# A change to a kernel

A Trainium2 kernel in raw Bass. Each change is traced through the code before it is run; then its result is given, and at the end why.

## The inputs

From the reference program:

~~~python
kernel_name = 'mk_metaformer_d1_conv_nhwc512_r4_12a823'
~~~

The reference program's inputs, by name, type and shape:

~~~text
x: float32 [2, 16, 64, 128]
L0_conv_ln_s_g: float32 [4, 128]
L0_conv_ln_s_b: float32 [4, 128]
L0_conv_w_qkv_s: float32 [4, 128, 384]
L0_conv_w_out_s: float32 [4, 128, 128]
L0_conv_b_out_s: float32 [4, 128]
L0_conv_ln_t_g: float32 [4, 128]
L0_conv_ln_t_b: float32 [4, 128]
L0_conv_w_qkv_t: float32 [4, 128, 384]
L0_conv_w_out_t: float32 [4, 128, 128]
L0_conv_b_out_t: float32 [4, 128]
L0_conv_ln_f_g: float32 [4, 128]
L0_conv_ln_f_b: float32 [4, 128]
L0_ffn_Wr: float32 [128, 8]
L0_ffn_W1: float32 [8, 128, 512]
L0_ffn_W2: float32 [8, 512, 128]
~~~

## The kernel

This version passes the check below. Parts that the changes do not touch are left out, as marked.

~~~python
from contextlib import ExitStack
import concourse.bass as bass
from concourse import mybir
ALU = mybir.AluOpType
ACT = mybir.ActivationFunctionType
F32 = mybir.dt.float32
BF16 = mybir.dt.bfloat16
AX_X = mybir.AxisListType.X
P = 128
BATCH, TIME, PATCH = 2, 16, 64
TOKENS = BATCH * TIME * PATCH
CHUNKS = TOKENS // P
HC = CHUNKS // BATCH
HT = TOKENS // BATCH
DEPTH, HEADS, DH = 4, 8, 16
PAIRS = HEADS // 2
BANK = 512
VW = DH + 1
EXPERTS, FF = 8, 512
FC = FF // P
CONV_EPS, NORM_EPS = 1e-6, 1e-5
SCALE = DH ** -0.5
WQ, WK, WQS, WKS, WV, WO, GAMMA, BETA, WCOLS = 0, 128, 256, 384, 512, 640, 768, 769, 770
class Branch:
    def __init__(self, name, block, groups):
        self.name = name
        self.block = block
        self.blocks = P // block
        self.parts = P // block
        self.groups = groups
        self.group_chunks = HC // groups
SPATIAL = Branch("s", 64, 2)
TEMPORAL = Branch("t", 32, 1)
S, T, C, F, E = "s", "t", "c", "f", "e"
def layer_steps(n):
    before = [("mix", n - 1, T, 1, 0), ("out", n - 1, T, 1, 0), ("stats", n - 1, F, 1, 0)] if n else []
    ended = [("normal", n - 1, F, 1, 0)] if n else []
    after = [("stats", n + 1, S, 0, 0)] if n + 1 < DEPTH else []
    onward = [("normal", n + 1, S, 0, 0), ("turn", n + 1, S, 0, 0), ("values", n + 1, S, 0, 0),
              ("project", n + 1, S, 0, 0)] if n + 1 < DEPTH else []
    return [
        ("score", n, S, 0, 0), *before, ("bias", n, S, 0, 0), ("score", n, S, 0, 1), ("mix", n, S, 0, 0),
        *ended, ("stats", n, S, 1, 0), ("mix", n, S, 0, 1), ("normal", n, S, 1, 0), ("bias", n, S, 1, 0),
        ("out", n, S, 0, 0), ("stats", n, T, 0, 0), ("turn", n, S, 1, 0), ("values", n, S, 1, 0),
        ("project", n, S, 1, 0), ("normal", n, T, 0, 0), ("bias", n, F, 0, 0),
        ("score", n, S, 1, 0), ("turn", n, T, 0, 0), ("values", n, T, 0, 0), ("project", n, T, 0, 0),
        ("score", n, S, 1, 1), ("mix", n, S, 1, 0), ("score", n, T, 0, 0), ("mix", n, S, 1, 1),
        ("out", n, S, 1, 0), ("stats", n, T, 1, 0), ("mix", n, T, 0, 0), ("normal", n, T, 1, 0),
        ("bias", n, F, 1, 0), ("out", n, T, 0, 0), ("stats", n, F, 0, 0), ("turn", n, T, 1, 0),
        ("values", n, T, 1, 0), ("project", n, T, 1, 0), ("normal", n, F, 0, 0), *after,
        ("score", n, T, 1, 0), *onward,
    ]
def all_steps():
    last = DEPTH - 1
    steps = [("stats", 0, C, 0, 0), ("stats", 0, C, 1, 0), ("normal", 0, C, 0, 0), ("stats", 0, S, 0, 0),
             ("normal", 0, C, 1, 0), ("normal", 0, S, 0, 0), ("turn", 0, S, 0, 0), ("values", 0, S, 0, 0),
             ("project", 0, S, 0, 0)]
    for n in range(DEPTH):
        steps += layer_steps(n)
    steps += [("stats", last, E, 0, 0), ("mix", last, T, 1, 0), ("normal", last, E, 0, 0), ("out", last, T, 1, 0),
              ("stats", last, F, 1, 0), ("turn", last, E, 0, 0), ("normal", last, F, 1, 0), ("stats", last, E, 1, 0),
              ("normal", last, E, 1, 0), ("turn", last, E, 1, 0)]
    return steps
USES = {"project": (8, 0, 0, 0), "values": (0, 0, 0, 2), "score": (0, 1, 0, 0), "turn": (0, 0, 2, 0),
        "out": (0, 0, 2, 2)}
class Step:
    def __init__(self, key, nth, used):
        self.step, self.layer, self.kind, self.half, self.group = key
        self.nth = nth
        self.proj, self.scores, self.turns, self.smalls = used
def numbered():
    used, seen, out = [0, 0, 0, 0], {}, {}
    for key in all_steps():
        step, kind = key[0], key[2]
        out[key] = Step(key, seen.get(step, 0), used)
        seen[step] = seen.get(step, 0) + 1
        takes = (0, 0, 4, 2 if kind == S else 4) if step == "mix" else USES.get(step, (0, 0, 0, 0))
        used = [a + b for a, b in zip(used, takes)]
    return out
STEPS = numbered()
PLAN = list(STEPS.values())
BRANCH = {S: SPATIAL, T: TEMPORAL}
def count_before(step, kinds, q):
    return sum(p.step == step and p.kind in kinds for p in PLAN[:PLAN.index(q)])
def metaformer(nc, x, w_s, w_t, vec_in, rope_s, rope_t, headmask, ident_in, pairmask,
               router, w1, w2, out):
    ctx = ExitStack()
    with ctx:
        def sb(name, shape, dt=F32):
            return ctx.enter_context(nc.sbuf_tensor(name, shape, dt))
        def sem(name):
            return ctx.enter_context(nc.semaphore(name))
        x_in = sb("x_in", [P, CHUNKS, P])
# ... lines 94 to 98 left out
        xnT = sb("xnT", [P, TOKENS])
# ... lines 100 to 107 left out
        prob = sb("prob", [P, 2, PAIRS, 4, P])
        probT = sb("probT", [P, 2, 4, PAIRS, P])
# ... lines 110 to 121 left out
        stats = sb("stats", [P, HC, 6])
# ... lines 123 to 137 left out
        before = sb("before", [P, EXPERTS, EXPERTS])
        rank = sb("rank", [P, CHUNKS, EXPERTS])
        score = ctx.enter_context(nc.psum_tensor("score", [P, 4, BANK], F32))
        turn = ctx.enter_context(nc.psum_tensor("turn", [P, 2, BANK], F32))
        small = ctx.enter_context(nc.psum_tensor("small", [P, 2, BANK], F32))
# ... lines 143 to 149 left out
        turn_full = sem("turn_full")
        turn_free = [sem(f"turn_free{i}") for i in range(2)]
        small_full = sem("small_full")
        small_free = [sem(f"small_free{i}") for i in range(2)]
        proj_full = sem("proj_full")
# ... lines 155 to 160 left out
        prob_ready = sem("prob_ready")
        den_ready = sem("den_ready")
# ... lines 163 to 184 left out
        EXPERT_SEMS = [*w_loaded, h_full, h_free, y_full, y_free]
        def turn_end(eng):
            eng.drain().then_inc(arrived, 1)
            eng.wait_ge(go, 1)
            eng.drain().then_inc(left, 1)
        def turn_clear(sp, sems, engines):
            sp.wait_ge(arrived, engines)
            sp.drain()
            for s in (*sems, arrived):
                sp.sem_clear(s)
            sp.drain().then_inc(go, 1)
            sp.wait_ge(left, engines)
            sp.drain()
            sp.sem_clear(go)
            sp.sem_clear(left)
            sp.drain()
        def wait_read(eng, frees, use):
            eng.wait_ge(frees[use % 2], use // 2 + 1)
        def half_of(t, half):
            return t[:, half * HC:(half + 1) * HC, :]
        def flat(ap):
            return ap.rearrange("p c n -> p (c n)")
        block = ctx.enter_context(nc.Block())
        @block.sync
        def _(sp):
# ... lines 210 to 215 left out
            for n in range(DEPTH):
# ... lines 217 to 219 left out
                if n:
                    sp.wait_ge(small_full, STEPS["out", n - 1, T, 1, 0].smalls + 2)
                sp.dma_start(wt[:, :], w_t[n]).then_inc(wt_loaded, 16)
                if n + 1 < DEPTH:
                    sp.wait_ge(small_full, STEPS["out", n, S, 1, 0].smalls + 2)
                    sp.dma_start(ws[:, :], w_s[n + 1]).then_inc(ws_loaded, 16)
            sp.wait_ge(score_full, STEPS["score", DEPTH - 1, T, 1, 0].scores + 1)
            with sp.Fori(0, EXPERTS // 2) as pair:
                for s in range(2):
# ... lines 229 to 238 left out
        def _(pool):
# ... lines 240 to 243 left out
            for q in PLAN:
                if q.step == "stats":
                    pool.wait_ge(var_ready, q.nth + 1)
                    nc.gpsimd.tensor_tensor(rstd[:, q.nth % 4, :], veps[:, q.nth % 4, :], mhalf[:, :],
                                            ALU.pow).then_inc(rstd_ready, 1)
# ... lines 249 to 275 left out
        def _(act):
            act.wait_ge(loaded, 16 * 7)
            act.wait_ge(ready, 9)
            for q in PLAN:
                if q.step == "turn":
                    if q.kind == T:
                        act.wait_ge(wt_loaded, 16 * (q.layer + 1))
                    elif q.kind == S and q.layer:
                        act.wait_ge(ws_loaded, 16 * q.layer)
                    for t in range(2):
                        u = q.turns + t
                        act.wait_ge(turn_full, u + 1)
                        src = turn[:, u % 2, :]
                        dst = xnT[:, q.half * HT + t * BANK:q.half * HT + (t + 1) * BANK]
                        if q.kind == E:
                            nc.scalar.activation(dst, src, ACT.Copy).then_inc(turn_free[u % 2], 1)
                            continue
                        w = ws if q.kind == S else wt
# ... lines 294 to 297 left out
                        nc.scalar.activation(dst, src, ACT.Identity, bias=w[:, BETA:BETA + 1],
                                             scale=w[:, GAMMA:GAMMA + 1]).then_inc(turn_free[u % 2], 1)
                elif q.step == "values":
                    br = BRANCH[q.kind]
                    v = v_s if q.kind == S else v_t
                    for t in range(2):
                        u = q.smalls + t
                        act.wait_ge(small_full, u + 1)
                        b0 = q.half * 16 + t * 8
                        for i in range(br.parts):
                            rows = slice(i * br.block, (i + 1) * br.block)
                            src = small[rows, u % 2, :].rearrange("p (u g d) -> p u g d", u=8, d=DH)
                            last = nc.scalar.activation(v[rows, b0:b0 + 8, :, i * VW:i * VW + DH], src, ACT.Copy)
                        last.then_inc(small_free[u % 2], 1)
                elif q.step == "project":
                    for t in range(2):
                        tile = q.proj // 4 + t
                        cols = slice(q.half * HT + t * BANK, q.half * HT + (t + 1) * BANK)
                        act.wait_ge(rope_sum, 2 * tile + 2)
                        for e in range(2):
                            last = nc.scalar.activation(kE[:, e, cols], kR[:, tile % 2, :], ACT.Copy, scale=hmask[:, e:e + 1])
                        last.then_inc(key_ready, 1)
                elif q.step == "score":
                    i = q.scores
                    for h in range(2):
                        act.wait_ge(score_free, 2 * i + h + 1)
                        p = prob[:, i % 2, :, 2 * h:2 * h + 2, :].rearrange("p g k n -> p g (k n)")
                        nc.scalar.activation(p, p, ACT.Exp, scale=SCALE).then_inc(prob_ready, 1)
                elif q.step == "mix":
                    for k in range(0, 4, 2):
                        u = q.turns + k
                        act.wait_ge(turn_full, u + 1)
                        nc.scalar.activation(flat(probT[:, q.nth % 2, k, :, :]), turn[:, u % 2, :],
                                             ACT.Copy).then_inc(turn_free[u % 2], 1)
                elif q.step == "out":
                    for t in range(2):
                        u = q.turns + t
                        act.wait_ge(turn_full, u + 1)
                        src = turn[:, u % 2, :]
                        dst = oT[:, q.half * HT + t * BANK:q.half * HT + (t + 1) * BANK]
                        if q.kind == T:
                            src = src.rearrange("d (p t) -> d t p", t=TIME)
                            dst = oT[:, q.half * HT:(q.half + 1) * HT].rearrange("d (t p) -> d t p", p=PATCH)[
                                :, :, t * 32:(t + 1) * 32]
                        nc.scalar.activation(dst, src, ACT.Copy).then_inc(turn_free[u % 2], 1)
            act.wait_ge(lg_sub, 1)
            nc.scalar.activation(prb[:, :, :], lg[:, :, :], ACT.Exp).then_inc(lg_exp, 1)
            with act.Fori(0, EXPERTS // 2):
                for n in range(8):
                    if n >= 2:
                        act.wait_ge(y_full, n - 1)
                    for c in range(FC):
                        act.wait_ge(h_full, n * FC + c + 1)
                        nc.scalar.activation(hid[:, n % 2, c, :], score[:, c, :], ACT.Gelu).then_inc(h_free, 1)
                turn_end(act)
        @block.tensor
        def _(pe):
            pe.wait_ge(loaded, 16 * 7)
            def turned(srcs, u):
                if u >= 2:
                    wait_read(pe, turn_free, u - 2)
                for j, src in enumerate(srcs):
                    last = nc.tensor.transpose(turn[:, u % 2, j * P:(j + 1) * P], src, ident[:, :])
                last.then_inc(turn_full, 1)
            def small_bank(u):
                if u >= 2:
                    wait_read(pe, small_free, u - 2)
                return small[:, u % 2, :]
            for q in PLAN:
                br = BRANCH.get(q.kind)
                w = ws if q.kind == S else wt
                n = br.block if br else 0
                if q.step == "turn":
                    normal = STEPS["normal", q.layer, q.kind, q.half, 0]
                    for t in range(2):
                        pe.wait_ge(nrm_ready, 2 * normal.nth + t + 1)
                        c0 = q.half * HC + 4 * t
                        turned([x_nrm[:, c, :] for c in range(c0, c0 + 4)], q.turns + t)
                elif q.step == "values":
                    turn_step = STEPS["turn", q.layer, q.kind, q.half, 0]
                    for t in range(2):
                        wait_read(pe, turn_free, turn_step.turns + t)
                    for t in range(2):
                        bank = small_bank(q.smalls + t)
                        for v in range(8):
                            b = q.half * 16 + t * 8 + v
                            for i in range(br.parts):
                                if q.kind == S:
                                    tok = b * n
                                else:
                                    tok = (2 * (b // 4) + i // 2) * P + (b % 4) * n
                                h = i % 2
                                last = nc.tensor.matmul(bank[i * n:(i + 1) * n, v * 64:(v + 1) * 64], xnT[:, tok:tok + n],
                                                        w[:, WV + 64 * h:WV + 64 * h + 64], start=True, stop=True)
                        last.then_inc(small_full, 1)
                elif q.step == "project":
                    if q.scores:
                        pe.wait_ge(score_free, 2 * q.scores)
                    for t in range(2):
                        cols = xnT[:, q.half * HT + t * BANK:q.half * HT + (t + 1) * BANK]
                        for j, off in enumerate((WQ, WQS, WK, WKS)):
                            i = q.proj + 4 * t + j
                            if i >= 4:
                                pe.wait_ge(proj_free, i - 3)
                            nc.tensor.matmul(score[:, j, :], w[:, off:off + P], cols, start=True,
                                             stop=True).then_inc(proj_full, 1)
                elif q.step == "score":
                    proj = STEPS["project", q.layer, q.kind, q.half, 0]
                    pe.wait_ge(rope_sum, proj.proj // 2 + 4)
                    pe.wait_ge(key_ready, proj.proj // 4 + 2)
                    pe.wait_ge(proj_free, q.proj)
                    if q.scores:
                        pe.wait_ge(score_free, 2 * q.scores)
                    if q.kind == T:
                        for g in range(PAIRS):
                            nc.tensor.matmul(score[:, g, :], pmask[:, 0:P], pmask[:, P:P + BANK], start=True, stop=False,
                                             skip_group_check=True)
                    for c in range(br.group_chunks):
                        chunk = q.half * HC + q.group * br.group_chunks + c
                        for b in range(br.blocks):
                            tok = chunk * P + b * n
                            for g in range(PAIRS):
                                rows = slice(32 * g, 32 * g + 32)
                                last = nc.tensor.matmul(
                                    score[b * n:(b + 1) * n, g, c * 2 * n:(c + 1) * 2 * n], qT[rows, tok:tok + n],
                                    kE[rows, :, tok:tok + n], start=q.kind == S, stop=True,
                                    skip_group_check=q.kind == T, tile_position=(32 * g, b * n))
                    last.then_inc(score_full, 1)
                elif q.step == "mix":
                    group = STEPS["score", q.layer, q.kind, q.half, q.group]
                    values = STEPS["values", q.layer, q.kind, q.half, 0]
                    i = group.scores
                    v = v_s if q.kind == S else v_t
                    def turned_prob(k):
                        if k % 2 == 0:
                            pe.wait_ge(prob_ready, 2 * i + k // 2 + 1)
                        turned([prob[:, i % 2, g, k, :] for g in range(PAIRS)], q.turns + k)
                    def weighted(k):
                        wait_read(pe, turn_free, q.turns + k)
                        if q.kind == S:
                            unit, first, full = q.smalls + k // 2, k % 2 == 0, k % 2 == 1
                            blk0 = (q.half * HC + q.group * 4 + k) * 2
                        else:
                            unit, first, full = q.smalls + k, True, True
                            blk0 = q.half * 16 + k * 4
                        bank = small_bank(unit) if first else small[:, unit % 2, :]
                        if k == 0:
                            wait_read(pe, small_free, values.smalls)
                            wait_read(pe, small_free, values.smalls + 1)
                        cols = bank[:, 0:16 * VW].rearrange("p (c g w) -> p c g w", c=2, g=PAIRS)
                        if q.kind == S:
                            cols = cols[:, k % 2:k % 2 + 1, :, :]
                        for b in range(br.blocks):
                            for g in range(PAIRS):
                                last = nc.tensor.matmul(
                                    cols[b * n:(b + 1) * n, :, g, :],
                                    probT[:, q.nth % 2, k, g, b * n:(b + 1) * n], v[:, blk0 + b, g, :], start=True, stop=True)
                        if full:
                            last.then_inc(small_full, 1)
                    turned_prob(0)
                    turned_prob(1)
                    weighted(0)
                    turned_prob(2)
                    weighted(1)
                    turned_prob(3)
                    weighted(2)
                    weighted(3)
                elif q.step == "out":
                    mix = STEPS["mix", q.layer, q.kind, q.half, br.groups - 1]
                    units = 2 if q.kind == S else 4
                    for z in range(units - 2, units):
                        wait_read(pe, small_free, mix.smalls + z)
                    for t in range(2):
                        turned([o_nrm[:, q.half * 4 + c // 2, (c % 2) * P:(c % 2 + 1) * P] for c in range(4 * t, 4 * t + 4)],
                               q.turns + t)
                    for t in range(2):
                        if q.kind == T:
                            wait_read(pe, turn_free, q.turns + 1)
                        wait_read(pe, turn_free, q.turns + t)
                        bank = small_bank(q.smalls + t)
                        for j in range(4):
                            c = q.half * HC + 4 * t + j
                            last = nc.tensor.matmul(bank[:, j * P:(j + 1) * P], oT[:, c * P:(c + 1) * P], w[:, WO:WO + P],
                                                    start=True, stop=True)
                        last.then_inc(small_full, 1)
            def wait_features(half):
                q = STEPS["turn", DEPTH - 1, E, half, 0]
                wait_read(pe, turn_free, q.turns)
                wait_read(pe, turn_free, q.turns + 1)
            wait_features(0)
            wait_features(1)
            for z in range(2):
                wait_read(pe, small_free, STEPS["out", DEPTH - 1, T, 1, 0].smalls + z)
            for c in range(CHUNKS):
                last = nc.tensor.matmul(small[:, 0, c * EXPERTS:(c + 1) * EXPERTS], xnT[:, c * P:(c + 1) * P], rt[:, :],
                                        start=True, stop=True)
            last.then_inc(lg_ready, 1)
            pe.wait_ge(score_free, 2 * (STEPS["score", DEPTH - 1, T, 1, 0].scores + 1))
            pe.wait_ge(lg_sub, 1)
            with pe.Fori(0, EXPERTS // 2):
                def second(n):
                    if n >= 2:
                        pe.wait_ge(y_free, n - 1)
                    for j in range(4):
                        for c in range(FC):
                            if j == 0:
                                pe.wait_ge(h_free, n * FC + c + 1)
                            last = nc.tensor.matmul(small[:, n % 2, j * P:(j + 1) * P], hid[:, n % 2, c, j * P:(j + 1) * P],
                                                    w2_sb[:, n // 4, c, :], start=c == 0, stop=c == FC - 1)
                    last.then_inc(y_full, 1)
                for n in range(8):
                    pe.wait_ge(w_loaded[n // 4], 32)
                    for c in range(FC):
                        if n >= 1:
                            pe.wait_ge(h_free, (n - 1) * FC + c + 1)
                        nc.tensor.matmul(score[:, c, :], w1_sb[:, n // 4, c * P:(c + 1) * P],
                                         xnT[:, (n % 4) * BANK:(n % 4 + 1) * BANK], start=True, stop=True).then_inc(h_full, 1)
                    if n >= 1:
                        second(n - 1)
# ... lines 517 to 519 left out
        def _(dve):
            dve.wait_ge(ready, 3)
            for br, v in ((SPATIAL, v_s), (TEMPORAL, v_t)):
                for i in range(br.parts):
                    nc.vector.memset(v[i * br.block:(i + 1) * br.block, :, :, i * VW + DH:(i + 1) * VW], 1.0).then_inc(ready, 1)
            dve.wait_ge(loaded, 16 * 7)
            moments = 0
            finals = 0
            for q in PLAN:
                if q.step == "stats":
# ... lines 530 to 537 left out
                    for c in range(HC):
                        nc.vector.bn_stats(stats[:, c, :], src[:, q.half * HC + c, :]).then_inc(stat_done, 1)
                    moments += HC
                    dve.wait_ge(stat_done, moments)
                    for c in range(HC):
                        nc.vector.bn_aggr(mv[:, slot, c, :], stats[:, c, :]).then_inc(stat_done, 1)
                    moments += HC
                    dve.wait_ge(stat_done, moments)
                    eps = CONV_EPS if q.kind == C else NORM_EPS
                    nc.vector.tensor_scalar(veps[:, slot, :], mv[:, slot, :, 1], eps, None, ALU.add).then_inc(var_ready, 1)
                elif q.step == "normal":
# ... lines 549 to 551 left out
                    dst = {C: x_res, F: x_nrm}.get(q.kind, x_nrm)
                    dve.wait_ge(rstd_ready, stat.nth + 1)
                    for c in range(HC):
                        k = q.half * HC + c
                        last = nc.vector.tensor_scalar(dst[:, k, :], src[:, k, :], mv[:, slot, c, 0:1],
                                                       rstd[:, slot, c:c + 1], ALU.subtract, ALU.mult)
                        if c % 4 == 3:
                            last.then_inc(nrm_ready, 1)
                    if q.kind == C:
                        dve.wait_ge(nrm_ready, 2 * q.nth + 2)
                        dve.sem_inc(res_ready, 1)
                    if q.kind == F:
                        dve.wait_ge(nrm_ready, 2 * q.nth + 2)
                        scaled = half_of(x_nrm, q.half)
                        nc.vector.tensor_tensor(scaled, scaled, vec[:, q.layer % 2, 2:3, :].broadcast_to([P, HC, P]),
                                                ALU.mult).then_inc(fin_step, 1)
                        finals += 1
                        dve.wait_ge(fin_step, finals)
                        dve.wait_ge(bias_ready, STEPS["bias", q.layer, F, q.half, 0].nth + 1)
                        nc.vector.tensor_tensor(half_of(x_res, q.half), scaled, half_of(x_bias, q.half),
                                                ALU.add).then_inc(res_ready, 1)
                        dve.wait_ge(res_ready, 2 + 2 * q.layer + q.half + 1)
                elif q.step == "project":
                    table, length = (cs_s, PATCH) if q.kind == S else (cs_t, TIME)
                    for j in range(8):
                        i = q.proj + j
                        r = i // 2
                        dst = (rope1 if i % 2 == 0 else rope2)[:, r % 4, :]
                        if r >= 4:
                            dve.wait_ge(rope_sum, r - 3)
                        dve.wait_ge(proj_full, i + 1)
                        nc.vector.tensor_tensor(
                            dst.rearrange("p (s n) -> p s n", n=length),
                            score[:, i % 4, :].rearrange("p (s n) -> p s n", n=length),
                            table[:, i % 2, None, :].broadcast_to([P, BANK // length, length]), ALU.mult).then_inc(proj_free, 1)
                elif q.step == "score":
                    i = q.scores
                    block_len = BRANCH[q.kind].block
                    rows = 4 * BANK // block_len
                    dve.wait_ge(score_full, i + 1)
                    nc.vector.tensor_reduce(top[:, i % 2, 0:rows],
                                            score[:, :, :].rearrange("p g (r n) -> p (g r) n", n=block_len),
                                            AX_X, ALU.max).then_inc(top_ready, 1)
                    dve.wait_ge(top_ready, i + 1)
                    per = BANK // block_len
                    for h in range(2):
                        tops = top[:, i % 2, 0:rows].rearrange("p (g r) -> p g r", g=PAIRS)[:, :, h * per // 2:(h + 1) * per // 2]
                        nc.vector.tensor_tensor(
                            prob[:, i % 2, :, 2 * h:2 * h + 2, :].rearrange("p g k (r n) -> p g (k r) n", n=block_len),
                            score[:, :, h * 256:(h + 1) * 256].rearrange("p g (r n) -> p g r n", n=block_len),
                            tops[:, :, :, None].broadcast_to([P, PAIRS, per // 2, block_len]),
                            ALU.subtract).then_inc(score_free, 1)
                elif q.step == "mix":
                    def copied(k):
                        u = q.turns + k
                        dve.wait_ge(turn_full, u + 1)
                        nc.vector.tensor_copy(flat(probT[:, q.nth % 2, k, :, :]), turn[:, u % 2, :]).then_inc(turn_free[u % 2], 1)
                    def divided(z):
                        u = q.smalls + z
                        done = sum(2 if p.kind == S else 4 for p in PLAN[:PLAN.index(q)] if p.step == "mix")
                        dve.wait_ge(small_full, u + 1)
                        src = small[:, u % 2, 0:16 * VW].rearrange("p (h d) -> p h d", d=VW)
                        nc.vector.reciprocal(den[:, u % 2, :], src[:, :, DH]).then_inc(den_ready, 1)
                        dve.wait_ge(den_ready, done + z + 1)
                        nc.vector.tensor_tensor(o_nrm[:, q.half * 4 + q.group * 2 + z, :].rearrange("p (h d) -> p h d", d=DH),
                                                src[:, :, 0:DH], den[:, u % 2, :, None].broadcast_to([P, 16, DH]),
                                                ALU.mult).then_inc(small_free[u % 2], 1)
                    copied(1)
                    if q.kind == T:
                        divided(0)
                        divided(1)
                        copied(3)
                        divided(2)
                        divided(3)
                    else:
                        copied(3)
                        divided(0)
                        divided(1)
                elif q.step == "out" and q.kind == S:
                    dve.wait_ge(bias_ready, STEPS["bias", q.layer, S, q.half, 0].nth + 1)
                    dve.wait_ge(both_ready, q.layer + 1)
                    for t in range(2):
                        u = q.smalls + t
                        c0 = q.half * HC + 4 * t
                        dve.wait_ge(small_full, u + 1)
                        src = small[:, u % 2, :].rearrange("p (c n) -> p c n", n=P)
                        nc.vector.tensor_tensor(x_mid[:, c0:c0 + 4, :], src, x_bias[:, c0:c0 + 4, :], ALU.add).then_inc(mid_ready, 1)
                        nc.vector.tensor_tensor(x_sum[:, c0:c0 + 4, :], src, b_both[:, None, :].broadcast_to([P, 4, P]),
                                                ALU.add).then_inc(small_free[u % 2], 1)
                    dve.wait_ge(mid_ready, 2 * (2 * q.layer + q.half + 1))
                elif q.step == "out":
                    for t in range(2):
                        u = q.smalls + t
                        c0 = q.half * HC + 4 * t
                        dve.wait_ge(small_full, u + 1)
                        z = flat(x_sum[:, c0:c0 + 4, :])
                        nc.vector.tensor_tensor(z, small[:, u % 2, :], z, ALU.add).then_inc(small_free[u % 2], 1)
                    for t in range(2):
                        wait_read(dve, small_free, q.smalls + t)
            chain = [0]
            def link(ins):
                chain[0] += 1
                ins.then_inc(route, 1)
                dve.wait_ge(route, chain[0])
            link(nc.vector.memset(before[:, :, :], 0.0))
            for e in range(1, EXPERTS):
                last = nc.vector.memset(before[:, e, 0:e], 1.0)
                last.then_inc(route, 1)
                chain[0] += 1
            dve.wait_ge(route, chain[0])
# ... lines 662 to 680 left out
            with dve.Fori(0, EXPERTS // 2) as pair:
                for n in range(8):
                    dve.wait_ge(y_full, n + 1)
                    for j in range(4):
                        c = (n % 4) * 4 + j
                        last = nc.vector.scalar_tensor_tensor(
                            out=x_in[:, c, :], in0=small[:, n % 2, j * P:(j + 1) * P],
                            scalar=gate[:, c, n // 4, bass.ds(pair, 1)], in1=x_in[:, c, :], op0=ALU.mult, op1=ALU.add)
                    last.then_inc(y_free, 1)
                turn_end(dve)
def rope_table(length):
    import numpy as np
    freq = (1.0 / np.float32(10000.0) ** (np.arange(0, DH, 2, dtype=np.float32) / np.float32(DH))).astype(np.float32)
    angle = (np.arange(length, dtype=np.float32)[:, None] * freq[None, :]).astype(np.float32)
    angle = np.repeat(angle, 2, axis=-1).T
    sign = np.where(np.arange(DH) % 2 == 0, -1.0, 1.0)[:, None]
    cos = np.tile(np.cos(angle.astype(np.float64)), (HEADS, 1))
    sin = np.tile(np.sin(angle.astype(np.float64)) * sign, (HEADS, 1))
    return np.ascontiguousarray(np.stack([cos, sin], axis=1).astype(np.float32))
def kernel(**inputs):
# ... lines 701 to 704 left out
    def packed(tag):
        qkv = a[f"L0_conv_w_qkv_{tag}"]
        q, k, v = qkv[:, :, 0:P], qkv[:, :, P:2 * P], qkv[:, :, 2 * P:3 * P]
        swap = np.arange(P) ^ 1
        v = v.reshape(DEPTH, P, PAIRS, 2, DH).transpose(0, 1, 3, 2, 4).reshape(DEPTH, P, P)
        w = np.concatenate([q, k, q[:, :, swap], k[:, :, swap], v, a[f"L0_conv_w_out_{tag}"],
                            a[f"L0_conv_ln_{tag}_g"][:, :, None], a[f"L0_conv_ln_{tag}_b"][:, :, None]], axis=2)
        return np.ascontiguousarray(w)
# ... lines 713 to 733 left out
    args = [nc.dram_tensor(f"in_{k}", v.shape, mybir.dt.from_np(v.dtype), kind="ExternalInput").ap()
            for k, v in arrays.items()]
    out = nc.dram_tensor("out_x", (P, CHUNKS, P), F32, kind="ExternalOutput").ap()
# ... lines 737 to 741 left out
~~~

## The check

Each version is built for the chip and then run in the instruction-level simulator with its race detector on. The run must end, and the outputs must be finite and agree with the reference within bounds. A version can fail by a data race, a semaphore race, a deadlock, NaN or inf, wrong values, a read of memory that it has not written, or a refusal by the build. The simulator fills memory that was never written with NaN and refuses most reads of bytes that still belong to an earlier tile.

## Change 1, to the kernel above

~~~diff
--- before.py
+++ after.py
@@ -33,36 +33,47 @@
 TEMPORAL = Branch("t", 32, 1)
 S, T, C, F, E = "s", "t", "c", "f", "e"
 def layer_steps(n):
-    before = [("mix", n - 1, T, 1, 0), ("out", n - 1, T, 1, 0), ("stats", n - 1, F, 1, 0)] if n else []
-    ended = [("normal", n - 1, F, 1, 0)] if n else []
-    after = [("stats", n + 1, S, 0, 0)] if n + 1 < DEPTH else []
-    onward = [("normal", n + 1, S, 0, 0), ("turn", n + 1, S, 0, 0), ("values", n + 1, S, 0, 0),
-              ("project", n + 1, S, 0, 0)] if n + 1 < DEPTH else []
+    p = n - 1
+    lead = [("head", p, T, 1, 0)] if n else []
+    before = [("mix", p, T, 1, 0), ("divide", p, T, 1, 0)] if n else []
+    after = [("divide", p, T, 1, 1), ("out", p, T, 1, 0), ("stats", p, F, 1, 0)] if n else []
+    ended = [("normal", p, F, 1, 0)] if n else []
+    then = [("stats", n + 1, S, 0, 0)] if n + 1 < DEPTH else []
+    onward = [("normal", n + 1, S, 0, 0)] if n + 1 < DEPTH else []
+    turn = [("turn", n + 1, S, 0, 0)] if n + 1 < DEPTH else []
+    ahead = [("project", n + 1, S, 0, 0), ("values", n + 1, S, 0, 0)] if n + 1 < DEPTH else []
     return [
-        ("score", n, S, 0, 0), *before, ("bias", n, S, 0, 0), ("score", n, S, 0, 1), ("mix", n, S, 0, 0),
-        *ended, ("stats", n, S, 1, 0), ("mix", n, S, 0, 1), ("normal", n, S, 1, 0), ("bias", n, S, 1, 0),
-        ("out", n, S, 0, 0), ("stats", n, T, 0, 0), ("turn", n, S, 1, 0), ("values", n, S, 1, 0),
-        ("project", n, S, 1, 0), ("normal", n, T, 0, 0), ("bias", n, F, 0, 0),
-        ("score", n, S, 1, 0), ("turn", n, T, 0, 0), ("values", n, T, 0, 0), ("project", n, T, 0, 0),
-        ("score", n, S, 1, 1), ("mix", n, S, 1, 0), ("score", n, T, 0, 0), ("mix", n, S, 1, 1),
-        ("out", n, S, 1, 0), ("stats", n, T, 1, 0), ("mix", n, T, 0, 0), ("normal", n, T, 1, 0),
-        ("bias", n, F, 1, 0), ("out", n, T, 0, 0), ("stats", n, F, 0, 0), ("turn", n, T, 1, 0),
-        ("values", n, T, 1, 0), ("project", n, T, 1, 0), ("normal", n, F, 0, 0), *after,
-        ("score", n, T, 1, 0), *onward,
+        *lead, ("score", n, S, 0, 0), ("most", n, S, 0, 0), *before, ("less", n, S, 0, 0), *after,
+        ("bias", n, S, 0, 0), ("head", n, S, 0, 0), ("score", n, S, 0, 1), ("most", n, S, 0, 1),
+        ("mix", n, S, 0, 0), ("less", n, S, 0, 1), ("divide", n, S, 0, 0), *ended, ("stats", n, S, 1, 0),
+        ("bias", n, S, 1, 0), ("head", n, S, 0, 1), ("mix", n, S, 0, 1), ("divide", n, S, 0, 1),
+        ("normal", n, S, 1, 0), ("out", n, S, 0, 0), ("stats", n, T, 0, 0),
+        ("turn", n, S, 1, 0), ("project", n, S, 1, 0), ("normal", n, T, 0, 0), ("bias", n, F, 0, 0),
+        ("turn", n, T, 0, 0), ("project", n, T, 0, 0), ("values", n, S, 1, 0),
+        ("score", n, S, 1, 0), ("most", n, S, 1, 0), ("values", n, T, 0, 0), ("less", n, S, 1, 0),
+        ("head", n, S, 1, 0), ("score", n, S, 1, 1), ("most", n, S, 1, 1), ("mix", n, S, 1, 0),
+        ("less", n, S, 1, 1), ("divide", n, S, 1, 0), ("head", n, S, 1, 1), ("score", n, T, 0, 0),
+        ("most", n, T, 0, 0), ("mix", n, S, 1, 1), ("divide", n, S, 1, 1), ("less", n, T, 0, 0),
+        ("out", n, S, 1, 0), ("stats", n, T, 1, 0), ("head", n, T, 0, 0), ("mix", n, T, 0, 0),
+        ("divide", n, T, 0, 0), ("divide", n, T, 0, 1), ("normal", n, T, 1, 0), ("bias", n, F, 1, 0),
+        ("out", n, T, 0, 0), ("stats", n, F, 0, 0), ("turn", n, T, 1, 0), ("project", n, T, 1, 0),
+        ("normal", n, F, 0, 0), *then, ("values", n, T, 1, 0), ("score", n, T, 1, 0), *onward,
+        ("most", n, T, 1, 0), *turn, ("less", n, T, 1, 0), *ahead,
     ]
 def all_steps():
     last = DEPTH - 1
     steps = [("stats", 0, C, 0, 0), ("stats", 0, C, 1, 0), ("normal", 0, C, 0, 0), ("stats", 0, S, 0, 0),
-             ("normal", 0, C, 1, 0), ("normal", 0, S, 0, 0), ("turn", 0, S, 0, 0), ("values", 0, S, 0, 0),
-             ("project", 0, S, 0, 0)]
+             ("normal", 0, C, 1, 0), ("normal", 0, S, 0, 0), ("turn", 0, S, 0, 0), ("project", 0, S, 0, 0),
+             ("values", 0, S, 0, 0)]
     for n in range(DEPTH):
         steps += layer_steps(n)
-    steps += [("stats", last, E, 0, 0), ("mix", last, T, 1, 0), ("normal", last, E, 0, 0), ("out", last, T, 1, 0),
+    steps += [("stats", last, E, 0, 0), ("head", last, T, 1, 0), ("mix", last, T, 1, 0), ("divide", last, T, 1, 0),
+              ("divide", last, T, 1, 1), ("normal", last, E, 0, 0), ("out", last, T, 1, 0),
               ("stats", last, F, 1, 0), ("turn", last, E, 0, 0), ("normal", last, F, 1, 0), ("stats", last, E, 1, 0),
               ("normal", last, E, 1, 0), ("turn", last, E, 1, 0)]
     return steps
 USES = {"project": (8, 0, 0, 0), "values": (0, 0, 0, 2), "score": (0, 1, 0, 0), "turn": (0, 0, 2, 0),
-        "out": (0, 0, 2, 2)}
+        "head": (0, 0, 2, 0), "out": (0, 0, 2, 2)}
 class Step:
     def __init__(self, key, nth, used):
         self.step, self.layer, self.kind, self.half, self.group = key
@@ -74,14 +85,12 @@
         step, kind = key[0], key[2]
         out[key] = Step(key, seen.get(step, 0), used)
         seen[step] = seen.get(step, 0) + 1
-        takes = (0, 0, 4, 2 if kind == S else 4) if step == "mix" else USES.get(step, (0, 0, 0, 0))
+        takes = (0, 0, 2, 2 if kind == S else 4) if step == "mix" else USES.get(step, (0, 0, 0, 0))
         used = [a + b for a, b in zip(used, takes)]
     return out
 STEPS = numbered()
 PLAN = list(STEPS.values())
 BRANCH = {S: SPATIAL, T: TEMPORAL}
-def count_before(step, kinds, q):
-    return sum(p.step == step and p.kind in kinds for p in PLAN[:PLAN.index(q)])
 def metaformer(nc, x, w_s, w_t, vec_in, rope_s, rope_t, headmask, ident_in, pairmask,
                router, w1, w2, out):
     ctx = ExitStack()
@@ -317,17 +326,17 @@
                         for e in range(2):
                             last = nc.scalar.activation(kE[:, e, cols], kR[:, tile % 2, :], ACT.Copy, scale=hmask[:, e:e + 1])
                         last.then_inc(key_ready, 1)
-                elif q.step == "score":
-                    i = q.scores
+                elif q.step == "less":
+                    i = STEPS["score", q.layer, q.kind, q.half, q.group].scores
                     for h in range(2):
                         act.wait_ge(score_free, 2 * i + h + 1)
                         p = prob[:, i % 2, :, 2 * h:2 * h + 2, :].rearrange("p g k n -> p g (k n)")
                         nc.scalar.activation(p, p, ACT.Exp, scale=SCALE).then_inc(prob_ready, 1)
-                elif q.step == "mix":
-                    for k in range(0, 4, 2):
+                elif q.step in ("head", "mix"):
+                    for k in range(2):
                         u = q.turns + k
                         act.wait_ge(turn_full, u + 1)
-                        nc.scalar.activation(flat(probT[:, q.nth % 2, k, :, :]), turn[:, u % 2, :],
+                        nc.scalar.activation(flat(probT[:, q.nth % 2, k + 2 * (q.step == "mix"), :, :]), turn[:, u % 2, :],
                                              ACT.Copy).then_inc(turn_free[u % 2], 1)
                 elif q.step == "out":
                     for t in range(2):
@@ -423,17 +432,18 @@
                                     kE[rows, :, tok:tok + n], start=q.kind == S, stop=True,
                                     skip_group_check=q.kind == T, tile_position=(32 * g, b * n))
                     last.then_inc(score_full, 1)
+                elif q.step == "head":
+                    i = STEPS["score", q.layer, q.kind, q.half, q.group].scores
+                    pe.wait_ge(prob_ready, 2 * i + 1)
+                    for k in range(2):
+                        turned([prob[:, i % 2, g, k, :] for g in range(PAIRS)], q.turns + k)
                 elif q.step == "mix":
-                    group = STEPS["score", q.layer, q.kind, q.half, q.group]
+                    i = STEPS["score", q.layer, q.kind, q.half, q.group].scores
+                    head = STEPS["head", q.layer, q.kind, q.half, q.group]
                     values = STEPS["values", q.layer, q.kind, q.half, 0]
-                    i = group.scores
                     v = v_s if q.kind == S else v_t
-                    def turned_prob(k):
-                        if k % 2 == 0:
-                            pe.wait_ge(prob_ready, 2 * i + k // 2 + 1)
-                        turned([prob[:, i % 2, g, k, :] for g in range(PAIRS)], q.turns + k)
                     def weighted(k):
-                        wait_read(pe, turn_free, q.turns + k)
+                        wait_read(pe, turn_free, head.turns + k if k < 2 else q.turns + k - 2)
                         if q.kind == S:
                             unit, first, full = q.smalls + k // 2, k % 2 == 0, k % 2 == 1
                             blk0 = (q.half * HC + q.group * 4 + k) * 2
@@ -454,12 +464,11 @@
                                     probT[:, q.nth % 2, k, g, b * n:(b + 1) * n], v[:, blk0 + b, g, :], start=True, stop=True)
                         if full:
                             last.then_inc(small_full, 1)
-                    turned_prob(0)
-                    turned_prob(1)
                     weighted(0)
-                    turned_prob(2)
+                    pe.wait_ge(prob_ready, 2 * i + 2)
+                    turned([prob[:, i % 2, g, 2, :] for g in range(PAIRS)], q.turns)
                     weighted(1)
-                    turned_prob(3)
+                    turned([prob[:, i % 2, g, 3, :] for g in range(PAIRS)], q.turns + 1)
                     weighted(2)
                     weighted(3)
                 elif q.step == "out":
@@ -584,14 +593,18 @@
                             dst.rearrange("p (s n) -> p s n", n=length),
                             score[:, i % 4, :].rearrange("p (s n) -> p s n", n=length),
                             table[:, i % 2, None, :].broadcast_to([P, BANK // length, length]), ALU.mult).then_inc(proj_free, 1)
-                elif q.step == "score":
-                    i = q.scores
+                elif q.step == "most":
+                    i = STEPS["score", q.layer, q.kind, q.half, q.group].scores
                     block_len = BRANCH[q.kind].block
                     rows = 4 * BANK // block_len
                     dve.wait_ge(score_full, i + 1)
                     nc.vector.tensor_reduce(top[:, i % 2, 0:rows],
                                             score[:, :, :].rearrange("p g (r n) -> p (g r) n", n=block_len),
                                             AX_X, ALU.max).then_inc(top_ready, 1)
+                elif q.step == "less":
+                    i = STEPS["score", q.layer, q.kind, q.half, q.group].scores
+                    block_len = BRANCH[q.kind].block
+                    rows = 4 * BANK // block_len
                     dve.wait_ge(top_ready, i + 1)
                     per = BANK // block_len
                     for h in range(2):
@@ -601,32 +614,18 @@
                             score[:, :, h * 256:(h + 1) * 256].rearrange("p g (r n) -> p g r n", n=block_len),
                             tops[:, :, :, None].broadcast_to([P, PAIRS, per // 2, block_len]),
                             ALU.subtract).then_inc(score_free, 1)
-                elif q.step == "mix":
-                    def copied(k):
-                        u = q.turns + k
-                        dve.wait_ge(turn_full, u + 1)
-                        nc.vector.tensor_copy(flat(probT[:, q.nth % 2, k, :, :]), turn[:, u % 2, :]).then_inc(turn_free[u % 2], 1)
-                    def divided(z):
-                        u = q.smalls + z
-                        done = sum(2 if p.kind == S else 4 for p in PLAN[:PLAN.index(q)] if p.step == "mix")
+                elif q.step == "divide":
+                    mix = STEPS["mix", q.layer, q.kind, q.half, q.group if q.kind == S else 0]
+                    first = mix.smalls + (0 if q.kind == S else 2 * q.group)
+                    for z in range(2):
+                        u = first + z
                         dve.wait_ge(small_full, u + 1)
                         src = small[:, u % 2, 0:16 * VW].rearrange("p (h d) -> p h d", d=VW)
                         nc.vector.reciprocal(den[:, u % 2, :], src[:, :, DH]).then_inc(den_ready, 1)
-                        dve.wait_ge(den_ready, done + z + 1)
+                        dve.wait_ge(den_ready, 2 * q.nth + z + 1)
                         nc.vector.tensor_tensor(o_nrm[:, q.half * 4 + q.group * 2 + z, :].rearrange("p (h d) -> p h d", d=DH),
                                                 src[:, :, 0:DH], den[:, u % 2, :, None].broadcast_to([P, 16, DH]),
                                                 ALU.mult).then_inc(small_free[u % 2], 1)
-                    copied(1)
-                    if q.kind == T:
-                        divided(0)
-                        divided(1)
-                        copied(3)
-                        divided(2)
-                        divided(3)
-                    else:
-                        copied(3)
-                        divided(0)
-                        divided(1)
                 elif q.step == "out" and q.kind == S:
                     dve.wait_ge(bias_ready, STEPS["bias", q.layer, S, q.half, 0].nth + 1)
                     dve.wait_ge(both_ready, q.layer + 1)
~~~

### Trace

1. Hunks in order.
 - `layer_steps` / `all_steps`: the plan gains "head", "most", "less" and "divide". "project" moves in front of "values" everywhere, and `project n T 0` moves in front of `score n S 1 0`.
 - `USES` / `numbered`: a mix takes 2 turns instead of 4, and a head takes 2. `count_before` goes.
 - ACT: Exp moves to "less". The probT copies for k = 0..3 are all on ACT, split over head (k 0, 1) and mix (k 2, 3).
 - PE: the first two prob transposes move to "head". `weighted` waits on `head.turns + k` or `q.turns + k - 2`.
 - DVE: the max is "most" and the subtract is "less". The tensor_copy of probT is removed, with its waits on `turn_full`. The divide is its own step, with `den_ready` at `2 * q.nth + z + 1`.

2. Does every slot number still agree between head and mix? ACT writes `probT[:, q.nth % 2, k + 2 * (q.step == "mix"), ...]` with the head's or the mix's nth, and PE reads with the mix's nth. Head order in a layer is T1 of the layer before, S00, S01, S10, S11, T0; mix order is the same. In layer 0 there is no lead, so S00 is 0 for both, and T0 is 4 for both. Layer 1 starts with T1 as 5 for both. The final head and mix are both 23. The slots agree.

3. Turn bank numbering: head S00 takes u and u+1, and its mix takes later ones, all in PLAN order. PE and ACT both walk PLAN, and ACT is now the only reader of `turn`. Each bank's `turn_free` counts therefore rise in order. `wait_read` asks for use // 2 + 1, and each use adds one to its own parity. The uses per step are even, so parity holds.

4. The removed DVE waits on `turn_full`: they also kept DVE from overwriting `prob[:, i % 2]` while PE still transposed score i-2. What replaces them? less i must follow something on DVE that covers mix i-2.
 - less S10 follows divide S00, and less S11 follows divide S01.
 - less T0 follows divide S10, and less T1 follows divide S11.
 - less S00 follows the earlier layer's divide T0, and less S01 follows divide T1 group 1.
 Each divide waits `small_full` up to its mix's final unit. PE raises that on matmuls issued after all four transposes, and the Trainium skill's TensorE page states that MATMULs complete in program order. This WAR is closed by `dve.wait_ge(small_full, u + 1)`.

5. probT write-after-read: head nth writes slot nth % 2, last read by mix nth-2. In the plan head nth follows mix nth-1 on PE, so the transposes behind `turn_full` come after those reads. No fault there.

6. `den_ready`: divides are numbered 0, 1, 2, ... and each gives two increments, so the target 2·nth + z + 1 is exact. Temporal mixes have divides with groups 0 and 1, giving units smalls+0, 1 then smalls+2, 3. PE's unit 2 waits for unit 0 to be freed by divide group 0, which needs only `small_full` of units 0 and 1. Between them DVE has at most less S00, which waits on `top_ready` from the preceding most. No cycle.

7. Score PSUM: most and less both follow `score_full`, and project and the next score wait `score_free` 2·q.scores. project n+1 S 0 follows less T1 in the plan, so its wait can be met.

8. Moving project ahead of values: which instruction tells PE that ACT has written xnT? The writer is ACT in "turn", `nc.scalar.activation(dst, src, ACT.Identity, ...)`, incrementing `turn_free[u % 2]`. On PE, "values" has
 `for t in range(2): wait_read(pe, turn_free, turn_step.turns + t)`.
 "project" on PE has only
 `if q.scores: pe.wait_ge(score_free, 2 * q.scores)` and `if i >= 4: pe.wait_ge(proj_free, i - 3)`,
 then `nc.tensor.matmul(score[:, j, :], w[:, off:off + P], cols, ...)` with cols from xnT. The diff leaves this branch as it was, and it is wholly printed. In the earlier order the values step ran first on the same PE stream, so its waits covered project too.

9. Run layer 0 by hand. The plan begins stats, normals, then `turn 0 S 0`, `project 0 S 0`, `values 0 S 0`.
 - PE turn, t = 0: waits nrm_ready, u = 0, so no turn_free wait; four transposes into bank 0, turn_full = 1.
 - t = 1: u = 1, again no turn_free wait; bank 1, turn_full = 2.
 - PE project: q.scores = 0, so no score_free wait; q.proj = 0, so i = 0..3 have no proj_free wait.
 The matmul with xnT columns 0:512 issues right behind the transposes. ACT's write of those columns waits turn_full >= 1, and nothing orders it with that read. At t = 1 the waits are proj_free 1..4, raised by DVE on the score banks; they say nothing about ACT's write of columns 512:1024.

10. Could another wait cover it? PE's `loaded` wait concerns inputs, and nrm_ready comes from DVE. ACT's omitted lines before its activation can only delay the write; they put no wait on PE. So the first project matmuls read xnT bytes that ACT has not been made to finish, and in layer 0 those bytes had no earlier write in the printed lines.

11. Later trips: project n S 1 follows turn S 1 at once, and project T 0 follows turn T 0 with no PE wait on those turns' frees. The same hole recurs there, with stale xnT from the earlier use.

12. Remaining places: values T 0 and S 1 read xnT before their halves are rewritten, and v_s / v_t halves are separate. project T 0 now follows project S 1 without a score between. Whether Pool guards kR there lies in omitted lines. `count_before` has no printed use left.

13. Weighing: the missing xnT ordering is certain and comes first, at `project 0 S 0`. With the race detector on, the forecast is an unordered PE read against an ACT write of xnT. A read of unwritten bytes could be the fault if the race were not reported first.

Verdict before the run: it fails with a data race (chance of passing: 3 in 100).

### Result

The version failed with a data race.

~~~text
RaceCondition: Single-core race (core 0)
WRITE(xnT) without proper synchronization with prior op READ(xnT) which is PE instruction #12, but this WRITE is only synchronized with PE instructions through #4.
Prior Instruction I-1147 :  PE Matmult out=[dt.float32@score_set+1536:[[2048, 128], [1, 512]]] in=[dt.float32@xnT_set:[[2048, 128], [1, 512]], dt.float32@ws_set+384:[[770, 128], [1, 128]]] start_tensor_calc=True stop_tensor_calc=True tile_size=(128, 128) tile_position=(0, 0)  update:S[proj_full]++1
Current Instruction I-388 : ACT Activation wait:S[turn_full]>=1 out=[dt.float32@xnT_set:[[2048, 128], [1, 512]]] in=[dt.float32@turn_set:[[1024, 128], [1, 512]], dt.float32@ws_set+769:[[770, 128], [1, 1]], dt.float32@ws_set+768:[[770, 128], [1, 1]], 0] func=ActivationFunctionType.Identity  update:S[turn_free0]++1
~~~

## Trying a fix

Steps 8 and 9 found it. PE #12 is the fourth matmul of `project 0 S 0` at t = 0 (score offset 1536, ws offset 384); #4 ends the transposes behind `turn_full` 1. The repair must give each project tile its own `turn_free` wait.

~~~diff
--- before.py
+++ after.py
@@ -404,4 +404,5 @@
                         pe.wait_ge(score_free, 2 * q.scores)
                     for t in range(2):
+                        wait_read(pe, turn_free, STEPS["turn", q.layer, q.kind, q.half, 0].turns + t)
                         cols = xnT[:, q.half * HT + t * BANK:q.half * HT + (t + 1) * BANK]
                         for j, off in enumerate((WQ, WQS, WK, WKS)):
~~~

Each tile's matmuls now follow the ACT write of exactly their 512 columns, in every layer and for both branches; the same wait carries the weight load that ACT awaited. Every turn precedes its project in the plan, so no cycle appears. The remaining risk is kR: project S 1 and project T 0 now run without a score between them, and Pool's guard lies in left-out lines, though it likely waits on `key_ready`. A pass is expected. Chance of passing: 86 in 100.

The patched version failed with a data race.

~~~text
RaceCondition: Single-core race (core 0)
READ(xnT) without proper synchronization with prior op WRITE(xnT) which is Activation instruction #32, but this READ is only synchronized with Activation instructions through #31.
Prior Instruction I-445 : ACT Activation wait:S[turn_full]>=16 out=[dt.float32@xnT_set+8:[[2048, 128], [16, 64], [1, 8]]] in=[dt.float32@turn_set+512:[[1024, 128], [1, 64], [64, 8]], dt.float32@wt_set+769:[[770, 128], [1, 1]], dt.float32@wt_set+768:[[770, 128], [1, 1]], 0] func=ActivationFunctionType.Identity  update:S[turn_free1]++1
Current Instruction I-1457 :  PE Matmult wait:S[proj_free]>=13 out=[dt.float32@score_set:[[2048, 128], [1, 512]]] in=[dt.float32@xnT_set:[[2048, 128], [1, 512]], dt.float32@wt_set:[[770, 128], [1, 128]]] start_tensor_calc=True stop_tensor_calc=True tile_size=(128, 128) tile_position=(0, 0)  update:S[proj_full]++1
~~~

### A second try, on top of the first

The first fault is gone: the run passes `project 0 S 0` and `project 0 S 1`. The first patch fell short for the temporal branch. `turn_full` 16 is u = 15: the first turn takes 2, heads and mixes S00 and S01 take 8, `out` 2, turn S 1 2, so turn T 0 is 14 and 15. `proj_free` 13 is i = 16, the first matmul of project T 0. The ACT output starts at offset 8 with pattern [16, 64], [1, 8]: it spans the whole half, so both temporal banks feed each 512-column read. At t = 0 the patch waited only for use 14. A temporal project must also wait for use 15 first, as `out` already does for T; `values` and `wait_features` wait for both, and spatial tiles are contiguous.

~~~diff
--- before.py
+++ after.py
@@ -404,4 +404,6 @@
                         pe.wait_ge(score_free, 2 * q.scores)
                     for t in range(2):
+                        if q.kind == T:
+                            wait_read(pe, turn_free, STEPS["turn", q.layer, q.kind, q.half, 0].turns + 1)
                         wait_read(pe, turn_free, STEPS["turn", q.layer, q.kind, q.half, 0].turns + t)
                         cols = xnT[:, q.half * HT + t * BANK:q.half * HT + (t + 1) * BANK]
~~~

Both ACT writes of a temporal turn now precede either tile's matmuls, and spatial tiles keep their own wait. PE has issued both transposes before it enters the project, so ACT can raise both counts and no cycle appears. What remains is kR between project S 1 and project T 0, whose Pool guard lies in left-out lines and likely rests on `key_ready`; nothing else printed relies on the old order of values and project. Chance of passing: 88 in 100.

The patched version passed the check.

The run confirms that two added waits, with the later bank awaited first for a temporal project, order PE's xnT reads; the patched version was not run on a chip. The fault is cured and the plan order kept. Spatial tiles still wait one by one, and the waits left in `values` are now redundant. The first try's "exactly their 512 columns" is false for temporal turns. Its "must give each project tile its own `turn_free` wait" is too strict: both waits could stand before the first tile, as they do in `values`. Both forecasts guessed at Pool's left-out guard of kR.

## Why change 1 failed

The deciding rule, that engines synchronize only through semaphores, is in the Trainium skill's architecture page, which calls unsynced access to one memory a real hazard.

The second run adds a rule: a read must be ordered after every earlier write that reaches its bytes.

The fault is real on a chip: PE could project columns ACT has not yet written. No run shows the resulting values.

The trace in hindsight. Steps 8 and 9 decided the first fault. Step 9 ran layer 0 by hand only for a spatial turn, where each bank fills its own 512 columns. Step 11 names the hole at project T 0, but no step notes that a temporal bank reaches both tiles, which the second run showed.

Step 11 is false for `project 0 S 1`: "with stale xnT from the earlier use". Before layer 0's steps the plan turns only half 0, so `project 0 S 1` reads columns 1024:2048, which no printed line writes before `turn 0 S 1` itself. The missing wait it names there is real, and the added lines serve every `project`.

Step 4's "Each divide waits `small_full` up to its mix's final unit" is false for group 0 of a temporal mix, which waits only for units 0 and 1, whose matmuls PE issues before the fourth transpose. Group 1 waits for the final unit and also precedes the `less` steps in question, so the conclusion holds.

Step 12's kR doubt rested on left-out lines. The patched version keeps the same plan order, so the simulator met no fault there; the code stays unseen.

To carry over. When a plan is reordered so that one consumer of a buffer runs before another on the same engine, check which consumer's branch holds the wait for the producer; a later consumer may have been covered only by the earlier one's wait. When moving that wait, check from the producer's access pattern which of its writes each read touches.
